# A change to a kernel

A Trainium2 kernel in raw Bass. Each change is traced through the code before it is run; then its result is given, and at the end why.

## The inputs

From the reference program:

~~~python
kernel_name = 'mk_early_fusion_d1_tok_img512_r4_22b54b'
~~~

The reference program's inputs, by name, type and shape:

~~~text
x: float32 [8, 3, 112, 112]
txt: float32 [8, 128, 128]
L0_tok_W_patch: float32 [768, 128]
L0_tok_b_patch: float32 [128]
L0_tok_pos_embed: float32 [1, 49, 128]
L0_tok_W_coord: float32 [128, 8]
L0_tok_b_coord: float32 [8]
L0_tok_W_spinor: float32 [128, 4]
L0_tok_b_spinor: float32 [4]
L0_tok_W_embed: float32 [8, 128]
L0_tok_b_embed: float32 [128]
L0_tok_ln_gamma: float32 [128]
L0_tok_ln_beta: float32 [128]
L0_tok_W_out: float32 [128, 128]
L0_tok_b_out: float32 [128]
L0_attn_W_qkv: float32 [128, 384]
L0_attn_b_qkv: float32 [384]
L0_attn_W_out: float32 [128, 128]
L0_attn_b_out: float32 [128]
L0_attn_decay_logits: float32 [8]
L0_attn_ln_g: float32 [128]
L0_attn_ln_b: float32 [128]
L0_ffn_attn_w: float32 [128, 1]
L0_ffn_attn_b: float32 [1]
L0_ffn_gate_w: float32 [128, 8]
L0_ffn_gate_b: float32 [8]
L0_ffn_w1: float32 [8, 128, 512]
L0_ffn_b1: float32 [8, 512]
L0_ffn_w2: float32 [8, 512, 128]
L0_ffn_b2: float32 [8, 128]
~~~

## The kernel

This version passes the check below. Parts that the changes do not touch are left out, as marked.

~~~python
from contextlib import ExitStack
import numpy as np
import concourse.bass as bass
from concourse import mybir
F32 = mybir.dt.float32
BF16 = mybir.dt.bfloat16
I32 = mybir.dt.int32
U32 = mybir.dt.uint32
ALU = mybir.AluOpType
ACT = mybir.ActivationFunctionType
AX_X = mybir.AxisListType.X
BATCH, CHANNELS, IMAGE, PATCH = 8, 3, 112, 16
GRID = IMAGE // PATCH
PATCHES = GRID * GRID
PATCH_DIM = CHANNELS * PATCH * PATCH
PATCH_CHUNKS = PATCH_DIM // 128
TEXT = 128
D = 128
COORDS, SPINOR = 8, 4
SPINOR_AT = 32
SEQ = PATCHES + TEXT
COLS = BATCH * SEQ
TOK_COLS = BATCH * PATCHES
TOK_HALF = TOK_COLS // 2
HEADS = 8
HEAD = D // HEADS
EXPERTS, HIDDEN, TOP = 8, 512, 2
HID_CHUNKS = HIDDEN // 128
EPS = 1e-5
PER = 2
GROUPS = BATCH // PER
GC = PER * SEQ
BANK = 512
LO = 128
HI = SEQ - LO
PAIR_COLS = 2 * SEQ + 2 * HI
MASKED = 3.0e38
UNITS = BATCH * TOP
WARM_UPS = 10
LATE_GROUPS = (1, 2, 3)
TEXT_A, TEXT_B, IMG_A, IMG_B = range(4)
SET_COLS = (BATCH // 2 * TEXT, BATCH // 2 * TEXT, TOK_HALF, TOK_HALF)
SET_AT = [sum(SET_COLS[:n]) for n in range(5)]
MATS = [("center", D), ("ones_mean", D), ("coord_spinor", D), ("pos", PATCHES), ("embed", D), ("spinor_sum", D),
# ... lines 45 to 47 left out
VECS = ["b_patch", "b_coord_spinor", "b_embed", "tok_gamma", "tok_beta", "b_tok_out", "b_q", "b_k", "b_attn_out",
        "decay", "attn_gamma", "attn_beta", "pool_w", "pool_b"]
EARLY = 6
AT = {}
for _name, _n in MATS[:EARLY] + [(_v, 1) for _v in VECS] + MATS[EARLY:]:
    AT[_name] = (sum(n for _, n in AT.values()), _n)
PARAM_COLS = sum(n for _, n in AT.values())
EARLY_COLS = AT[MATS[EARLY][0]][0]
W1_AT, W2_AT, B1_AT, B2_AT = 0, HIDDEN, 2 * HIDDEN, 2 * HIDDEN + HID_CHUNKS
EXPERT_COLS = B2_AT + 1
def build(nc, patches, text, w_patch, params, experts, out):
    ctx = ExitStack()
    with ctx:
        def sb(name, shape, dt=F32):
            return ctx.enter_context(nc.sbuf_tensor(name, shape, dt))
        def sem(name):
            return ctx.enter_context(nc.semaphore(name))
# ... lines 65 to 116 left out
        pooled = sb("pooled", [128, BATCH])
        gl = sb("gl", [PER, GROUPS, 5, EXPERTS])
        gate_idx = sb("gate_idx", [PER, GROUPS, EXPERTS], U32)
        gate_cat = sb("gate_cat", [PER, GROUPS, 2, TOP])
        gate_rows = sb("gate_rows", [PER, GROUPS, 2, PER * TOP])
        gate_all = sb("gate_all", [128, UNITS])
        expert_of = sb("expert_of", [1, UNITS], I32)
        w_slots = sb("w_slots", [128, 4, EXPERT_COLS])
        hid_slots = sb("hid_slots", [128, 2, HID_CHUNKS, SEQ])
        eo_slots = sb("eo_slots", [128, 2, SEQ])
        acc_sb = sb("acc_sb", [128, SEQ])
        w_fix = [w_slots[:, k, :] for k in range(4)]
        hid = [hid_slots[:, k, :, :] for k in range(2)]
        eo = [eo_slots[:, k, :] for k in range(2)]
        acc = acc_sb[:]
        out_sb = rden
        ps = ctx.enter_context(nc.psum_tensor("ps", [128, 8 * BANK], F32))
        def P(name):
            at, n = AT[name]
            return prm[:, at:at + n]
        def bank(k, n=GC, rows=slice(0, 128), at=0):
            return ps[rows, k * BANK + at:k * BANK + at + n]
        def gcols(t, g):
            return t[:, g * GC:(g + 1) * GC]
        def bcols(t, b):
            return t[:, b * SEQ:(b + 1) * SEQ]
        def rcols(t, b):
            return t[:, bass.ds(b * SEQ, SEQ)]
        VALUE, AV, POST_X, POST_Y = range(4, 8)
        ROW = 32
        PAIRS = HEADS // 2
        HIGH_AT = 2 * SEQ
        def row_group(j):
            return slice(ROW * j, ROW * j + ROW)
        def score_banks(n):
            two = ps[:, 2 * n * BANK:(2 * n + 2) * BANK].rearrange("p (k c) -> p k c", k=2)
            return two[:, :, 0:PAIR_COLS]
        OUT_BANKS = (AV, VALUE)
        GATE_AT = PER * SEQ
        SPREAD_AT = GATE_AT + EXPERTS
        GATE_BANKS = (VALUE, 3, POST_X, POST_X)
        SPREAD_BANKS = (VALUE, POST_Y, POST_X, POST_Y)
        def post_x(g):
            return (POST_X, POST_Y, POST_X, VALUE)[g]
        def post_y(g):
            return (POST_Y, POST_X, POST_Y, AV)[g]
        SET_BANKS = ((4, 5, 5, 4), (6, 7, 7, 6), (1, 0, 0, 1), (AV, AV, POST_Y, POST_X))
        def set_view(t, s):
            half = s % 2
            by_batch = t[:, :].rearrange("p (b l) -> p b l", b=BATCH)[:, half * BATCH // 2:(half + 1) * BATCH // 2, :]
            return by_batch[:, :, 0:PATCHES] if s >= IMG_A else by_batch[:, :, PATCHES:SEQ]
        def shaped(flat):
            return flat.rearrange("p (b l) -> p b l", b=BATCH // 2)
        def out_place(u, k):
            if isinstance(u, int) and u < 2:
                return bank(POST_Y, SEQ, at=u * SEQ)
            return bank(OUT_BANKS[k % 2], SEQ)
        def set_bank(s, which):
            if s == IMG_B and which < 2:
                return bank(AV, SET_COLS[s], at=which * SET_COLS[s])
            return bank(SET_BANKS[s][which], SET_COLS[s])
        def dense(t, s):
            return t[:, SET_AT[s]:SET_AT[s + 1]]
        def set_decay(t, s):
            part = t[:, 0:PATCHES] if s >= IMG_A else t[:, PATCHES:SEQ]
            return part.unsqueeze(1).to_broadcast([128, BATCH // 2, part.shape[1]])
        def tok_bank(a, which):
            return bank(2 * a + which, TOK_HALF)
        patch_w_loaded = sem("patch_w_loaded")
        early_params_loaded = sem("early_params_loaded")
        patches_loaded = [sem(f"patches_loaded{n}") for n in range(2)]
        params_loaded = sem("params_loaded")
        masks_ready = sem("masks_ready")
        pair_mask_ready = sem("pair_mask_ready")
        bias_v_ready = sem("bias_v_ready")
        neg_mask_ready = sem("neg_mask_ready")
        pair_decay_ready = sem("pair_decay_ready")
        q_pair_ready = [sem(f"q_pair_ready{n}") for n in range(4)]
        experts_loaded = sem("experts_loaded")
        acc_ready = sem("acc_ready")
        out_stored = sem("out_stored")
        q_elu_ready = [sem(f"q_elu_ready{n}") for n in range(4)]
        k_elu_ready = [sem(f"k_elu_ready{n}") for n in range(4)]
        k_dec_ready = [sem(f"k_dec_ready{n}") for n in range(4)]
        k_sum_ready = sem("k_sum_ready")
        qk_sum_ready = sem("qk_sum_ready")
        decay_ready = sem("decay_ready")
        gates_shifted = sem("gates_shifted")
        gate_exp_ready = sem("gate_exp_ready")
        text_loaded = [sem(f"text_loaded{n}") for n in range(2)]
        setup_act = sem("setup_act")
        ln1_centered = [sem(f"ln1_centered{n}") for n in range(4)]
        ln1_squared = [sem(f"ln1_squared{n}") for n in range(4)]
        ln1_var_done = [sem(f"ln1_var_done{n}") for n in range(4)]
        ln1_log = [sem(f"ln1_log{n}") for n in range(4)]
        ln1_rstd_ready = [sem(f"ln1_rstd_ready{n}") for n in range(4)]
        q_done = [sem(f"q_done{n}") for n in range(4)]
# ... lines 214 to 240 left out
        score_bias_ready = sem("score_bias_ready")
        pool_exp_ready = sem("pool_exp_ready")
        down_done = sem("down_done")
        up_done = sem("up_done")
        hid_ready = sem("hid_ready")
        gate_shift_ready = sem("gate_shift_ready")
        gate_logits_ready = sem("gate_logits_ready")
        eo_ready = sem("eo_ready")
        v_zeroed = sem("v_zeroed")
# ... lines 250 to 265 left out
        masked = sem("masked")
        rectified = sem("rectified")
        att_ready = sem("att_ready")
        h1_ready = sem("h1_ready")
# ... lines 270 to 276 left out
        gates_summed = sem("gates_summed")
        gate_step = [sem(f"gate_step{n}") for n in range(GROUPS)]
        gate_rows_ready = sem("gate_rows_ready")
        gate_bcast_done = sem("gate_bcast_done")
        gates_ready = sem("gates_ready")
        w_fixed = sem("w_fixed")
        block = ctx.enter_context(nc.Block())
# ... lines 284 to 313 left out
            def decay_keys(s):
                pool.wait_ge(k_elu_ready[s], 1)
                nc.gpsimd.tensor_tensor(set_view(k_dec, s), set_view(k_seq, s), set_decay(decay_k, s),
                                        ALU.mult).then_inc(k_dec_ready[s], 1)
# ... lines 318 to 341 left out
        def _(act):
            nc.scalar.dma_start(patch_in[:, 0, :, :], patches[:, 0, :, :]).then_inc(patches_loaded[0], 16)
            nc.scalar.dma_start(set_view(h, TEXT_A), text[:, 0:BATCH // 2, :]).then_inc(text_loaded[0], 16)
            nc.scalar.dma_start(set_view(h, TEXT_B), text[:, BATCH // 2:BATCH, :]).then_inc(text_loaded[1], 16)
            nc.scalar.preload_act_table_set("natural_log_exp_and_others")
            act.wait_ge(early_params_loaded, 16)
            nc.scalar.activation(lam[:, 0:1], P("decay"), ACT.Exp, scale=-1.0).then_inc(setup_act, 1)
            def square_of_set(s):
                act.wait_ge(ln1_centered[s], 1)
                nc.scalar.activation(dense(sq1, s), set_bank(s, 0), ACT.Square).then_inc(ln1_squared[s], 1)
            def log_of_set(s):
                act.wait_ge(ln1_var_done[s], 1)
                nc.scalar.activation(dense(sq1, s), set_bank(s, 1), ACT.Ln, bias=eps_col[:, 0:1])\
                    .then_inc(ln1_log[s], 1)
            def rstd_of_set(s):
                act.wait_ge(ln1_log[s], 1)
                nc.scalar.activation(dense(rstd1, s), dense(sq1, s), ACT.Exp, scale=-0.5)\
                    .then_inc(ln1_rstd_ready[s], 1)
            def q_exponent(s):
                act.wait_ge(q_done[s], 1)
                nc.scalar.activation(dense(q_exp, s), set_bank(s, 2), ACT.Exp, bias=P("b_q"))\
                    .then_inc(q_parts_ready[s], 1)
            def q_positive(s):
                nc.scalar.activation(set_view(q_seq, s), shaped(set_bank(s, 2)), ACT.Relu, bias=P("b_q"))\
                    .then_inc(q_parts_ready[s], 1)
            def q_parts(s):
                q_exponent(s)
                q_positive(s)
# ... lines 370 to 390 left out
            def manifold_bias(a):
                act.wait_ge(manifold_done, a + 1)
                nc.scalar.activation(manifold[:, a, :], tok_bank(a, 0), ACT.Identity, bias=P("b_embed"))\
                    .then_inc(manifold_ready, 1)
            def tok_square(a):
                act.wait_ge(tok_centered, a + 1)
                nc.scalar.activation(tok_sq[:, a, :], tok_bank(a, 0), ACT.Square).then_inc(tok_squared, 1)
# ... lines 398 to 427 left out
            def rectify(b):
                act.wait_ge(relu_scores_done, b + 1)
                nc.scalar.activation(s_all[b % 2][:, 2:4, :], score_banks(1), ACT.Relu).then_inc(rectified, 1)
            def den_reciprocal(g):
                act.wait_ge(den_done, g + 1)
                nc.scalar.activation(den_log[g % 2][:], bank(VALUE), ACT.Ln, bias=eps_col[:, 1:2],
                                     scale=float(HEAD) ** -0.5)\
                    .then_inc(den_log_ready, 1)
                act.wait_ge(den_log_ready, g + 1)
                nc.scalar.activation(gcols(rden, g), den_log[g % 2][:], ACT.Exp, scale=-1.0)\
                    .then_inc(rden_ready, 1)
            def square_out(g):
                act.wait_ge(out_done, g + 1)
                nc.scalar.activation(sq2[:, g % 2, :], bank(post_x(g)), ACT.Square, bias=out_stat[:, 3:4])\
                    .then_inc(out_squared, 1)
            def rstd_out(g):
                act.wait_ge(out_var_done, g + 1)
                nc.scalar.activation(sq2[:, g % 2, :], bank(post_y(g)), ACT.Ln, bias=eps_col[:, 0:1])\
                    .then_inc(out_log, 1)
                act.wait_ge(out_log, g + 1)
                nc.scalar.activation(rstd2[:, g % 2, :], sq2[:, g % 2, :], ACT.Exp, scale=-0.5)\
                    .then_inc(out_rstd_ready, 1)
            def square_h1(g):
                act.wait_ge(h1_centered, g + 1)
                nc.scalar.activation(sq2[:, g % 2, :], bank(post_y(g)), ACT.Square).then_inc(h1_squared, 1)
            def rstd_h1(g):
                act.wait_ge(h1_var_done, g + 1)
                nc.scalar.activation(sq2[:, g % 2, :], bank(post_x(g)), ACT.Ln, bias=eps_col[:, 0:1])\
                    .then_inc(h1_log, 1)
                act.wait_ge(h1_log, g + 1)
                nc.scalar.activation(rstd2[:, g % 2, :], sq2[:, g % 2, :], ACT.Exp, scale=-0.5)\
                    .then_inc(h1_rstd_ready, 1)
            def exp_pool(g):
                act.wait_ge(score_bias_ready, g + 1)
                for b in (PER * g, PER * g + 1):
                    nc.scalar.activation(bcols(pool_exp, b), bank(post_x(g), SEQ, at=(b % PER) * SEQ), ACT.Exp,
                                         bias=score_bias[:, b:b + 1], accum_out=exp_sum[:, b:b + 1])\
                        .then_inc(pool_exp_ready, 1)
            def gelu_hidden(u, k):
                if not isinstance(u, int) or u >= 2:
                    act.wait_ge(down_done, u - 1)
                for c in range(HID_CHUNKS):
                    if c % 2 == 0:
                        act.wait_ge(up_done, u * 2 + (c // 2 + 1))
                    nc.scalar.activation(hid[k % 2][:, c, :], bank(2 * (k % 2) + c // 2, SEQ, at=(c % 2) * SEQ),
                                         ACT.Gelu, bias=w_fix[k][:, B1_AT + c:B1_AT + c + 1]).then_inc(hid_ready, 1)
            def exp_gate(g):
                act.wait_ge(gate_shift_ready, g + 1)
                nc.scalar.activation(gl[:, g, 2, :], gl[:, g, 0, :], ACT.Exp, bias=gl[:, g, 1, 0:1],
                                     accum_out=gl[:, g, 1, 1:2]).then_inc(gate_exp_ready, 1)
            rectify(0)
            square_of_set(IMG_B)
            q_parts(TEXT_B)
            log_of_set(IMG_B)
            rstd_of_set(IMG_B)
            k_parts(TEXT_B)
            rectify(1)
            den_reciprocal(0)
            q_parts(IMG_B)
            k_parts(IMG_B)
            rectify(2)
            den_reciprocal(1)
            rectify(3)
            square_out(0)
            rstd_out(0)
            rectify(4)
            den_reciprocal(2)
            square_h1(0)
            rstd_h1(0)
            rectify(5)
            exp_pool(0)
            square_out(1)
            rstd_out(1)
            rectify(6)
            den_reciprocal(3)
            square_h1(1)
            rstd_h1(1)
            rectify(7)
            exp_pool(1)
            square_out(2)
            exp_gate(0)
            rstd_out(2)
            last = GROUPS - 1
            square_out(last)
            square_h1(last - 1)
            rstd_out(last)
            rstd_h1(last - 1)
            nc.scalar.preload_act_table(ACT.Gelu)
            gelu_hidden(0, 0)
            gelu_hidden(1, 1)
            square_h1(last)
            nc.scalar.preload_act_table_set("natural_log_exp_and_others")
            rstd_h1(last)
            exp_pool(last - 1)
            exp_pool(last)
            nc.scalar.preload_act_table(ACT.Gelu)
            def gelu_out(u, k):
                act.wait_ge(down_done, u + 1)
                if not isinstance(u, int) or u >= 2:
                    act.wait_ge(acc_ready, u - 1)
                if isinstance(u, int) and u == 0:
                    act.wait_ge(gate_logits_ready, GROUPS)
                nc.scalar.activation(eo[k % 2], out_place(u, k), ACT.Gelu,
                                     bias=w_fix[k][:, B2_AT:B2_AT + 1]).then_inc(eo_ready, 1)
            for k in range(2):
                gelu_hidden(k + 2, k + 2)
                gelu_out(k, k)
            gelu_out(2, 2)
            with act.Fori(1, UNITS // 4) as i:
                for k in range(4):
                    gelu_hidden(i * 4 + k, k)
                    gelu_out(i * 4 + (k - 1), (k + 3) % 4)
            gelu_out(UNITS - 1, 3)
        @block.vector
        def _(dve):
            dve.memset(eps_col[:, 0:1], EPS).then_inc(setup_vec, 1)
            dve.memset(eps_col[:, 1:2], 1e-6).then_inc(setup_vec, 1)
            dve.memset(ones[:], 1.0).then_inc(setup_vec, 1)
            dve.memset(coord_spin[:], 0.0).then_inc(setup_vec, 1)
            dve.memset(euler[:], float(np.e)).then_inc(v_zeroed, 1)
            for p in range(2):
                dve.memset(v_all[p][:], 0.0).then_inc(v_zeroed, 1)
            dve.wait_ge(setup_act, 1)
            dve.tensor_scalar(lam[:, 1:2], lam[:, 0:1], 1.0, None, ALU.add).then_inc(setup_vec, 1)
            dve.wait_ge(setup_vec, 5)
            dve.reciprocal(lam[:, 2:3], lam[:, 1:2]).then_inc(setup_vec, 1)
            dve.wait_ge(setup_vec, 6)
            dve.tensor_scalar(lam[:, 3:4], lam[:, 2:3], 0.01, 0.99, ALU.mult, ALU.add).then_inc(setup_vec, 1)
            def projection_weights():
                dve.wait_ge(params_loaded, 16)
                dve.reduce_sum(out_stat[:, 0:1], P("attn_out"), axis=AX_X).then_inc(w_out_step, 1)
                dve.tensor_scalar(pool_w128[:], ones[:, 0:128], P("pool_w"), None, ALU.mult).then_inc(w_out_step, 1)
                dve.wait_ge(w_out_step, 2)
                dve.tensor_scalar(out_stat[:, 1:2], out_stat[:, 0:1], 1.0 / D, None, ALU.mult)\
                    .then_inc(w_out_step, 1)
                dve.wait_ge(w_out_step, 3)
                dve.tensor_scalar(w_out_c[:], P("attn_out"), out_stat[:, 1:2], None, ALU.subtract)\
                    .then_inc(w_out_step, 1)
            def projection_bias():
                dve.wait_ge(v_done, 1)
                dve.tensor_tensor(out_stat[:, 3:4], P("b_attn_out"), bank(VALUE, 1, at=2 * D), ALU.subtract)\
                    .then_inc(w_out_step, 1)
            def decay_tables():
                dve.wait_ge(decay_ready, 2)
                dve.wait_ge(pair_mask_ready, 1)
                for r in range(2):
                    dve.tensor_scalar(decay_pair[:, r, :], decay_q[:], pair_mask[:, r:r + 1], float(HEAD) ** -0.5,
                                      ALU.mult, ALU.mult).then_inc(pair_decay_ready, 1)
            def pair_masks():
                dve.wait_ge(params_loaded, 16)
                dve.tensor_reduce(pair_mask[:], P("head_mask").rearrange("p (j r) -> p r j", r=2), axis=AX_X,
                                  op=ALU.add).then_inc(pair_mask_ready, 1)
# ... lines 580 to 585 left out
            def coordinates(a):
                dve.wait_ge(coords_done, a + 1)
                dve.tensor_scalar(coord_spin[0:COORDS, a, :], bank(2 * a + 1, TOK_HALF, slice(0, COORDS)),
                                  P("b_coord_spinor")[0:COORDS, :], None, ALU.add).then_inc(coords_ready, 1)
# ... lines 590 to 603 left out
            def tokens_out(a):
                dve.wait_ge(tok_out_done, a + 1)
                dve.tensor_scalar(set_view(h, IMG_A + a), shaped(tok_bank(a, 0)), P("b_tok_out"), None,
                                  ALU.add).then_inc(tok_in_h, 1)
            def normalize_set(s):
                dve.wait_ge(ln1_rstd_ready[s], 1)
                dve.tensor_tensor(set_view(xn, s), shaped(set_bank(s, 0)), shaped(dense(rstd1, s)),
                                  ALU.mult).then_inc(ln1_normed[s], 1)
            def elu_q(s):
                dve.wait_ge(q_parts_ready[s], 2)
                dve.scalar_tensor_tensor(out=set_view(q_seq, s), in0=shaped(dense(q_exp, s)), scalar=1.0,
                                         in1=set_view(q_seq, s), op0=ALU.min, op1=ALU.add).then_inc(q_elu_ready[s], 1)
# ... lines 616 to 634 left out
            def running_sums(b):
                dve.wait_ge(k_elu_ready[TEXT_A + b // 4], 1)
                dve.wait_ge(k_elu_ready[IMG_A + b // 4], 1)
                dve.tensor_tensor_scan(bcols(k_sum, b), lam[:, 3:4].to_broadcast([128, SEQ]), bcols(k_seq, b), 0.0,
                                       ALU.mult, ALU.add).then_inc(k_sum_ready, 1)
# ... lines 640 to 663 left out
            def add_value_bias(b):
                dve.wait_ge(v_done, b + 1)
                if b >= 2:
                    dve.wait_ge(av_done, b - 1)
                if b == 0:
                    dve.wait_ge(bias_v_ready, 1)
                halves = v_all[b % 2][:].rearrange("p (j r) (a c) -> p j (r a) c", r=2, a=2)[:, :, 0:4:3, :]
                dve.tensor_tensor(halves, bank(VALUE, 2 * D).rearrange("p (j r c) -> p j r c", r=2, c=HEAD),
                                  bias_v2[:].rearrange("p (j r c) -> p j r c", r=2, c=HEAD),
                                  ALU.add).then_inc(v_ready, 1)
            def mask(b):
                dve.wait_ge(mask_scores_done, b + 1)
                if b == 0:
                    dve.wait_ge(masks_ready, 3)
                dve.tensor_tensor(s_all[b % 2][:, 0:2, :], score_banks(0),
                                  mask_all[:].unsqueeze(1).to_broadcast([128, 2, PAIR_COLS]),
                                  ALU.mult).then_inc(masked, 1)
            def divide(b):
                dve.wait_ge(rden_ready, b // PER + 1)
                dve.wait_ge(av_done, b + 1)
                dve.tensor_tensor(bcols(att, b), bank(AV, SEQ), bcols(rden, b), ALU.mult).then_inc(att_ready, 1)
            def residual(g):
                dve.wait_ge(out_rstd_ready, g + 1)
                if g >= 2:
                    dve.wait_ge(h1_ready, g - 1)
                dve.scalar_tensor_tensor(out=attn_x[:, g % 2, :], in0=bank(post_x(g)), scalar=out_stat[:, 3:4],
                                         in1=rstd2[:, g % 2, :], op0=ALU.add, op1=ALU.mult).then_inc(out_mul, 1)
                dve.wait_ge(h_beta_ready, g // 2 + 1)
                dve.wait_ge(out_mul, g + 1)
                dve.scalar_tensor_tensor(out=gcols(h1, g), in0=attn_x[:, g % 2, :], scalar=P("attn_gamma"),
                                         in1=gcols(h_beta, g), op0=ALU.mult, op1=ALU.add).then_inc(h1_ready, 1)
            def normalize_h1(g):
                dve.wait_ge(h1_rstd_ready, g + 1)
                dve.tensor_tensor(gcols(xn3, g), bank(post_y(g)), rstd2[:, g % 2, :], ALU.mult).then_inc(h1_normed, 1)
            def score_shifts(g):
                two = slice(PER * g, PER * g + PER)
                dve.wait_ge(score_done, g + 1)
                dve.tensor_reduce(score_neg_max[:, two], bank(post_x(g)).rearrange("p (b l) -> p b l", b=PER),
                                  axis=AX_X, op=ALU.max, negate=True).then_inc(score_max_ready, 1)
                dve.wait_ge(score_max_ready, g + 1)
                dve.tensor_scalar(score_bias[:, two], score_neg_max[:, two], P("pool_b"), P("pool_b"), ALU.subtract,
                                  ALU.add).then_inc(score_bias_ready, 1)
            def pool_group(g):
                two = slice(PER * g, PER * g + PER)
                for b in (PER * g, PER * g + 1):
                    dve.wait_ge(pool_exp_ready, b + 1)
                    dve.scalar_tensor_tensor(out=pool_prod[:, b % 2, :], in0=bcols(xn3, b), scalar=1.0,
                                             in1=bcols(pool_exp, b), op0=ALU.mult, op1=ALU.mult,
                                             accum_out=pooled_raw[:, b:b + 1]).then_inc(pooled_step, 1)
                dve.reciprocal(exp_rsum[:, two], exp_sum[:, two]).then_inc(pooled_step, 1)
                dve.wait_ge(pooled_step, 3 * (g + 1))
                dve.tensor_tensor(pooled[:, two], pooled_raw[:, two], exp_rsum[:, two], ALU.mult)\
                    .then_inc(pooled_ready, 1)
            def gate_logits(g):
                dve.wait_ge(gate_done, g + 1)
                dve.tensor_tensor(gl[:, g, 0, :], bank(GATE_BANKS[g], EXPERTS, slice(0, PER), at=GATE_AT),
                                  P("bias_gate")[0:PER, :], ALU.add).then_inc(gate_logits_ready, 1)
                dve.wait_ge(gate_logits_ready, g + 1)
                dve.tensor_reduce(gl[:, g, 1, 0:1], gl[:, g, 0, :], axis=AX_X, op=ALU.max, negate=True)\
                    .then_inc(gate_shift_ready, 1)
            def gate_top(*groups):
                for g in groups:
                    dve.wait_ge(gate_exp_ready, g + 1)
                    if g in LATE_GROUPS:
                        dve.wait_ge(gates_summed, g - LATE_GROUPS[0] + 1)
                    dve.reciprocal(gl[:, g, 1, 2:3], gl[:, g, 1, 1:2]).then_inc(gate_step[g], 1)
                for g in groups:
                    dve.wait_ge(gate_step[g], 1)
                    dve.tensor_scalar(gl[:, g, 3, :], gl[:, g, 2, :], gl[:, g, 1, 2:3], None, ALU.mult)\
                        .then_inc(gate_step[g], 1)
                for g in groups:
                    dve.wait_ge(gate_step[g], 2)
                    dve.max(gl[:, g, 4, :], gl[:, g, 3, :]).then_inc(gate_step[g], 1)
                for g in groups:
                    dve.wait_ge(gate_step[g], 3)
                    dve.max_index(gate_idx[:, g, :], gl[:, g, 4, :], gl[:, g, 3, :]).then_inc(gate_step[g], 1)
                    dve.scalar_tensor_tensor(out=gl[:, g, 1, 3:4], in0=gl[:, g, 4, 0:1], scalar=1e-9,
                                             in1=gl[:, g, 4, 1:2], op0=ALU.add, op1=ALU.add)\
                        .then_inc(gate_step[g], 1)
                for g in groups:
                    dve.wait_ge(gate_step[g], 5)
                    dve.tensor_copy(gate_cat[:, g, 1, :], gate_idx[:, g, 0:TOP]).then_inc(gate_step[g], 1)
                    dve.reciprocal(gl[:, g, 1, 4:5], gl[:, g, 1, 3:4]).then_inc(gate_step[g], 1)
                for g in groups:
                    dve.wait_ge(gate_step[g], 7)
                    dve.tensor_scalar(gate_cat[:, g, 0, :], gl[:, g, 4, 0:TOP], gl[:, g, 1, 4:5], None, ALU.mult)\
                        .then_inc(gate_step[g], 1)
                for g in groups:
                    dve.wait_ge(gate_step[g], 8)
                    for kind in range(2):
                        dve.tensor_tensor(gate_rows[:, g, kind, :].rearrange("p (b s) -> p b s", s=TOP),
                                          P("diag")[0:PER, 0:PER * TOP].rearrange("p (b s) -> p b s", s=TOP),
                                          gate_cat[:, g, kind, :].unsqueeze(1).to_broadcast([PER, PER, TOP]),
                                          ALU.mult).then_inc(gate_rows_ready, 1)
            def shift_gates(g):
                dve.wait_ge(gate_shift_ready, g + 1)
                dve.tensor_scalar(gl[:, g, 4, :], gl[:, g, 0, :], gl[:, g, 1, 0:1], None, ALU.add)\
                    .then_inc(gates_shifted, 1)
            def sum_gates(g):
                dve.wait_ge(gate_exp_ready, g + 1)
                dve.reduce_sum(gl[:, g, 1, 1:2], gl[:, g, 2, :], axis=AX_X).then_inc(gates_summed, 1)
            def keep_gates(g):
                n = PER * TOP
                dve.wait_ge(gate_bcast_done, g + 1)
                src = SPREAD_BANKS[g]
                dve.tensor_copy(gate_all[:, g * n:(g + 1) * n], bank(src, n, at=SPREAD_AT)).then_inc(gates_ready, 1)
                dve.tensor_copy(expert_of[:, g * n:(g + 1) * n], bank(src, n, slice(0, 1), at=SPREAD_AT + n))\
                    .then_inc(gates_ready, 1)
            dve.wait_ge(v_zeroed, 3)
            projection_bias()
            add_value_bias(0)
            running_sums(0)
            running_sums(1)
            mask(0)
            normalize_set(IMG_B)
            add_value_bias(1)
            running_sums(2)
            running_sums(3)
            mask(1)
            elu_q(TEXT_B)
            divide(0)
            add_value_bias(2)
            pair_queries(TEXT_B)
            elu_k(TEXT_B)
            mask(2)
            elu_q(IMG_B)
            pair_queries(IMG_B)
            elu_k(IMG_B)
            decay_keys(IMG_B)
            divide(1)
            add_value_bias(3)
            mask(3)
            running_sums(4)
            running_sums(5)
            divide(2)
            add_value_bias(4)
            mask(4)
            residual(0)
            divide(3)
            add_value_bias(5)
            running_sums(6)
            running_sums(7)
            normalize_h1(0)
            mask(5)
            score_shifts(0)
            divide(4)
            add_value_bias(6)
            mask(6)
            residual(1)
            divide(5)
            add_value_bias(7)
            pool_group(0)
            normalize_h1(1)
            mask(7)
            score_shifts(1)
            gate_logits(0)
            divide(6)
            gate_top(0)
            pool_group(1)
            divide(7)
            residual(2)
            keep_gates(0)
            last = GROUPS - 1
            def fetch(u, k):
                if not isinstance(u, int) or u >= 4:
                    dve.wait_ge(eo_ready, u - 3)
                e = dve.value_load(expert_of[0:1, bass.ds(u, 1)], min_val=0, max_val=EXPERTS - 1)
                dve.tensor_copy(w_fix[k], expert_w[:, bass.ds(e, 1), :].rearrange("p a n -> p (a n)"))\
                    .then_inc(w_fixed, 1)
            def combine(b, u):
                dve.wait_ge(eo_ready, u + 1)
                dve.scalar_tensor_tensor(out=acc, in0=eo[0], scalar=gate_all[:, bass.ds(u, 1)],
                                         in1=rcols(h1, b), op0=ALU.mult, op1=ALU.add).then_inc(acc_ready, 1)
            def combine_last(b, u):
                dve.wait_ge(acc_ready, u)
                dve.wait_ge(eo_ready, u + 1)
                dve.scalar_tensor_tensor(out=rcols(out_sb, b), in0=eo[1], scalar=gate_all[:, bass.ds(u, 1)],
                                         in1=acc, op0=ALU.mult, op1=ALU.add).then_inc(acc_ready, 1)
                dve.wait_ge(acc_ready, u + 1)
            dve.wait_ge(experts_loaded, 16)
            dve.wait_ge(gates_ready, 2)
            fetch(0, 0)
            gate_logits(1)
            shift_gates(1)
            fetch(1, 1)
            residual(last)
            normalize_h1(last - 1)
            sum_gates(1)
            gate_top(1)
            score_shifts(last - 1)
            fetch(2, 2)
            keep_gates(1)
            fetch(3, 3)
            normalize_h1(last)
            score_shifts(last)
            pool_group(last - 1)
            gate_logits(last - 1)
            shift_gates(last - 1)
            pool_group(last)
            gate_logits(last)
            shift_gates(last)
            dve.wait_ge(gates_ready, 4)
            fetch(4, 0)
            combine(0, 0)
            fetch(5, 1)
            combine_last(0, 1)
            combine(1, 2)
            fetch(6, 2)
            sum_gates(last - 1)
            sum_gates(last)
            gate_top(last - 1, last)
            combine_last(1, 3)
            fetch(7, 3)
            keep_gates(last - 1)
            keep_gates(last)
            dve.wait_ge(gates_ready, 2 * GROUPS)
            with dve.Fori(1, UNITS // 4 - 1) as i:
                for n in range(2):
                    u = i * 4 + 2 * n
                    combine(i * 2 + n, u)
                    fetch(u + 4, 2 * n)
                    combine_last(i * 2 + n, u + 1)
                    fetch(u + 5, 2 * n + 1)
            for n in range(2):
                combine(BATCH - 2 + n, UNITS - 4 + 2 * n)
                combine_last(BATCH - 2 + n, UNITS - 3 + 2 * n)
        @block.tensor
        def _(pe):
            def mm(*args, **kw):
                return nc.tensor.matmul(*args, **kw)
            qkv = P("qkv")
            center = P("center")
            mean = P("ones_mean")
            def keep_warm(products, at):
                for _ in range(products):
                    mm(bank(at, SEQ), ones[:, 0:128], ones[:], start=True, stop=True)
# ... lines 900 to 916 left out
            def tok_center(a):
                pe.wait_ge(enh_ready, a + 1)
                mm(tok_bank(a, 0), center, x_enh[:, a, :], start=True, stop=True).then_inc(tok_centered, 1)
            def tok_variance(a):
                pe.wait_ge(tok_squared, a + 1)
                mm(tok_bank(a, 1), mean, tok_sq[:, a, :], start=True, stop=True).then_inc(tok_var_done, 1)
            def tok_project(a):
                pe.wait_ge(tok_normed, a + 1)
                mm(tok_bank(a, 0), P("tok_out"), tok_n[:, a, :], start=True, stop=True).then_inc(tok_out_done, 1)
# ... lines 926 to 931 left out
            def variance_set(s):
                pe.wait_ge(ln1_squared[s], 1)
                mm(set_bank(s, 1), mean, dense(sq1, s), start=True, stop=True).then_inc(ln1_var_done[s], 1)
# ... lines 935 to 944 left out
            pe.wait_ge(setup_vec, 3)
            keep_warm(WARM_UPS, POST_Y)
            pe.wait_ge(patch_w_loaded, 16)
            embed(0, 0, PATCH_CHUNKS)
# ... lines 949 to 966 left out
            def denominators(g):
                pe.wait_ge(qk_sum_ready, g + 1)
                pe.wait_ge(v_ready, (2, 3, 5, 7)[g])
                mm(bank(VALUE), P("block_ones"), gcols(qk_sum, g), start=True, stop=True).then_inc(den_done, 1)
            def values(b):
                if b == 0:
                    pe.wait_ge(k_parts_ready[TEXT_A], 2)
                else:
                    pe.wait_ge(v_ready, b)
                if b == 1:
                    pe.wait_ge(w_out_step, 5)
                if b in (2, 3, 5, 7):
                    pe.wait_ge(den_log_ready, (2, 3, 5, 7).index(b) + 1)
                at = b * SEQ
                mm(bank(VALUE, D), xn[:, at:at + LO], qkv[:, 2 * D:3 * D], start=True, stop=True)
                if b == 0:
                    mm(bank(VALUE, 1, at=2 * D), mean, P("b_attn_out"), start=True, stop=True)
                mm(bank(VALUE, D, at=D), xn[:, at + HI:at + SEQ], qkv[:, 2 * D:3 * D], start=True, stop=True)\
                    .then_inc(v_done, 1)
            def blank(b):
                if b == 0:
                    pe.wait_ge(neg_mask_ready, 2)
                    pe.wait_ge(tok_in_h, 2)
                else:
                    pe.wait_ge(rectified, b)
                for j in range(2, 4):
                    mm(bank(j, PAIR_COLS), ident16[:], neg_mask[:], start=True, stop=False)
            def scores(b):
                at = b * SEQ
                if b % 4 == 0:
                    pe.wait_ge(q_pair_ready[TEXT_A + b // 4], 1)
                    pe.wait_ge(q_pair_ready[IMG_A + b // 4], 1)
                    pe.wait_ge(k_dec_ready[TEXT_A + b // 4], 1)
                    pe.wait_ge(k_dec_ready[IMG_A + b // 4], 1)
                if b >= 1:
                    pe.wait_ge(masked, b)
                for j in range(PAIRS):
                    mm(bank(j, 2 * SEQ), k_dec[row_group(j), at:at + LO], q_pair[row_group(j), :, at:at + SEQ],
                       start=(j < 2), stop=(j < 2))
                for j in range(PAIRS):
                    high = mm(bank(j, 2 * HI, at=HIGH_AT), k_dec[row_group(j), at + HI:at + SEQ],
                              q_pair[row_group(j), :, at + LO:at + SEQ], start=(j < 2), stop=True)
                    if j == 1:
                        high.then_inc(mask_scores_done, 1)
                high.then_inc(relu_scores_done, 1)
            def attend(b):
                pe.wait_ge(v_ready, b + 1)
                pe.wait_ge(masked, b + 1)
                pe.wait_ge(rectified, b + 1)
                if b == 0:
                    pe.wait_ge(ln1_normed[IMG_B], 1)
                else:
                    pe.wait_ge(att_ready, b)
                p = b % 2
                for r in range(2):
                    for j in range(PAIRS):
                        mm(bank(AV, SEQ, row_group(j)), v_all[p][:, 2 * j + r, :],
                           s_all[p][:, j, r * SEQ:(r + 1) * SEQ], start=(r == 0), stop=False)
                    for j in range(PAIRS):
                        last = mm(bank(AV, HI, row_group(j), at=LO), v_all[p][:, HEADS + 2 * j + r, :],
                                  s_all[p][:, j, HIGH_AT + r * HI:HIGH_AT + (r + 1) * HI], start=False, stop=(r == 1))
                last.then_inc(av_done, 1)
            def project_out(g):
                pe.wait_ge(att_ready, PER * (g + 1))
                if g == 0:
                    pe.wait_ge(k_parts_ready[IMG_B], 2)
                elif g == GROUPS - 1:
                    pe.wait_ge(gates_ready, 2)
                mm(bank(post_x(g)), w_out_c[:], gcols(att, g), start=True, stop=True).then_inc(out_done, 1)
            def variance_out(g):
                pe.wait_ge(out_squared, g + 1)
                if g == 0:
                    pe.wait_ge(q_parts_ready[IMG_B], 2)
                elif g < GROUPS - 1:
                    pe.wait_ge(pool_exp_ready, PER * g)
                mm(bank(post_y(g)), mean, sq2[:, g % 2, :], start=True, stop=True).then_inc(out_var_done, 1)
            def center_h1(g):
                pe.wait_ge(h1_ready, g + 1)
                mm(bank(post_y(g)), center, gcols(h1, g), start=True, stop=True).then_inc(h1_centered, 1)
            def variance_h1(g):
                pe.wait_ge(h1_squared, g + 1)
                mm(bank(post_x(g)), mean, sq2[:, g % 2, :], start=True, stop=True).then_inc(h1_var_done, 1)
            def pool_scores(g):
                pe.wait_ge(h1_normed, g + 1)
                mm(bank(post_x(g)), pool_w128[:], gcols(xn3, g), start=True, stop=True).then_inc(score_done, 1)
            def gates(g):
                pe.wait_ge(pooled_ready, g + 1)
                if g == 0:
                    pe.wait_ge(v_ready, BATCH)
                elif g == 1:
                    pe.wait_ge(rectified, BATCH)
                elif g == GROUPS - 2:
                    pe.wait_ge(pool_exp_ready, PER * (g + 1))
                else:
                    pe.wait_ge(gate_logits_ready, g)
                mm(bank(GATE_BANKS[g], EXPERTS, slice(0, PER), at=GATE_AT), pooled[:, PER * g:PER * g + PER], P("gate"),
                   start=True, stop=True).then_inc(gate_done, 1)
            def spread_gates(g):
                pe.wait_ge(gate_rows_ready, 2 * (g + 1))
                if g == 0:
                    pe.wait_ge(gate_logits_ready, 1)
                elif g == 1:
                    pe.wait_ge(h1_normed, GROUPS - 1)
                elif g == GROUPS - 2:
                    pe.wait_ge(gate_logits_ready, GROUPS)
                else:
                    pe.wait_ge(eo_ready, 2)
                mm(bank(SPREAD_BANKS[g], 2 * PER * TOP, at=SPREAD_AT), ones[0:PER, 0:128],
                   gate_rows[:, g, :, :].rearrange("p k n -> p (k n)"), start=True, stop=True)\
                    .then_inc(gate_bcast_done, 1)
            values(0)
            tok_center(1)
            center_set(TEXT_B)
            tok_variance(1)
            variance_set(TEXT_B)
            tok_project(1)
            blank(0)
            scores(0)
            center_set(IMG_B)
            project_q(TEXT_B)
            project_k(TEXT_B)
            variance_set(IMG_B)
            values(1)
            blank(1)
            scores(1)
            denominators(0)
            attend(0)
            project_q(IMG_B)
            project_k(IMG_B)
            values(2)
            blank(2)
            scores(2)
            denominators(1)
            attend(1)
            values(3)
            blank(3)
            scores(3)
            project_out(0)
            attend(2)
            values(4)
            variance_out(0)
            blank(4)
            scores(4)
            denominators(2)
            attend(3)
            center_h1(0)
            values(5)
            variance_h1(0)
            blank(5)
            scores(5)
            pool_scores(0)
            project_out(1)
            attend(4)
            values(6)
            variance_out(1)
            blank(6)
            scores(6)
            denominators(3)
            attend(5)
            center_h1(1)
            values(7)
            variance_h1(1)
            blank(7)
            scores(7)
            pool_scores(1)
            project_out(2)
            gates(0)
            attend(6)
            variance_out(2)
            last = GROUPS - 1
            def up(u, k, b):
                pe.wait_ge(w_fixed, u + 1)
                if not isinstance(u, int) or u >= 2:
                    pe.wait_ge(hid_ready, u * 4 - 4)
                for c in range(HID_CHUNKS):
                    last = mm(bank(2 * (k % 2) + c // 2, SEQ, at=(c % 2) * SEQ),
                              w_fix[k][:, W1_AT + 128 * c:W1_AT + 128 * (c + 1)], rcols(xn3, b), start=True, stop=True)
                    if c % 2:
                        last.then_inc(up_done, 1)
            def down(u, k):
                pe.wait_ge(hid_ready, u * 4 + 4)
                if not isinstance(u, int) or u >= 4:
                    pe.wait_ge(eo_ready, u - 1)
                for c in range(HID_CHUNKS):
                    last = mm(out_place(u, k), w_fix[k][:, W2_AT + 128 * c:W2_AT + 128 * (c + 1)],
                              hid[k % 2][:, c, :], start=(c == 0), stop=(c == HID_CHUNKS - 1))
                last.then_inc(down_done, 1)
            attend(7)
            gates(1)
            spread_gates(0)
            project_out(last)
            center_h1(last - 1)
            variance_out(last)
            up(0, 0, 0)
            variance_h1(last - 1)
            pe.wait_ge(gate_logits_ready, 2)
            up(1, 1, 0)
            center_h1(last)
            pool_scores(last - 1)
            spread_gates(1)
            variance_h1(last)
            pe.wait_ge(gates_ready, 4)
            down(0, 0)
            down(1, 1)
            up(2, 2, 1)
            up(3, 3, 1)
            pool_scores(last)
            gates(last - 1)
            down(2, 2)
            gates(last)
            pe.wait_ge(pool_exp_ready, BATCH)
            for k in range(4):
                up(4 + k, k, 2 + k // TOP)
                down(3 + k, (k + 3) % 4)
                if k == 2:
                    spread_gates(last - 1)
                    spread_gates(last)
            with pe.Fori(2, UNITS // 4) as i:
                for k in range(4):
                    up(i * 4 + k, k, i * 2 + k // 2)
                    down(i * 4 + (k - 1), (k + 3) % 4)
            down(UNITS - 1, 3)
def _param_array(t):
    prm = np.zeros((128, PARAM_COLS), np.float32)
    def put(name, a, row=0):
        at, n = AT[name]
        a = np.asarray(a, np.float32)
        a = a[:, None] if a.ndim == 1 else a
        prm[row:row + a.shape[0], at:at + a.shape[1]] = a
    at, _ = AT["coord_spinor"]
    put("coord_spinor", t["L0_tok_W_coord"])
    prm[:, at + SPINOR_AT:at + SPINOR_AT + SPINOR] = t["L0_tok_W_spinor"]
    put("embed", t["L0_tok_W_embed"])
    put("tok_out", t["L0_tok_W_out"])
    put("qkv", t["L0_attn_W_qkv"])
    put("attn_out", t["L0_attn_W_out"])
    put("gate", t["L0_ffn_gate_w"])
    put("bias_v", np.broadcast_to(t["L0_attn_b_qkv"][2 * D:], (128, D)))
    put("bias_gate", np.broadcast_to(t["L0_ffn_gate_b"], (128, EXPERTS)))
    put("pos", t["L0_tok_pos_embed"][0].T)
    put("ones_mean", np.full((128, D), 1.0 / D))
    put("center", np.eye(D) - 1.0 / D)
    put("spinor_sum", np.ones((SPINOR, D)), SPINOR_AT)
    head_of = np.arange(D) // HEAD
    put("block_ones", head_of[:, None] == head_of[None, :])
    put("causal", np.arange(LO)[None, :] >= np.arange(128)[:, None])
    for n in range(2):
        put("causal_hi", np.arange(HI)[None, :] >= np.arange(HI)[:, None], 64 * n)
    put("position", np.broadcast_to(np.arange(SEQ), (128, SEQ)))
    put("head_mask", head_of[:, None] == np.arange(HEADS)[None, :])
    put("diag", np.repeat(np.eye(BATCH), TOP, axis=1))
    put("b_patch", t["L0_tok_b_patch"])
# ... lines 1219 to 1231 left out
    put("pool_b", np.broadcast_to(t["L0_ffn_attn_b"], (128,)))
    return prm
def kernel(**inputs):
    import concourse.bacc as _bacc
# ... lines 1236 to 1251 left out
    args = [nc.dram_tensor(k, a.shape, mybir.dt.from_np(a.dtype), kind="ExternalInput").ap()
            for k, a in arrays.items()]
    out = nc.dram_tensor("out", (D, COLS), F32, kind="ExternalOutput").ap()
    build(nc, *args, out)
    r = _run(nc, [arrays], core_ids=[0])
    return np.ascontiguousarray(r.results[0]["out"].reshape(D, BATCH, SEQ).transpose(1, 2, 0))
~~~

## The check

Each version is built for the chip and then run in the instruction-level simulator with its race detector on. The run must end, and the outputs must be finite and agree with the reference within bounds. A version can fail by a data race, a semaphore race, a deadlock, NaN or inf, wrong values, a read of memory that it has not written, or a refusal by the build. The simulator fills memory that was never written with NaN and refuses most reads of bytes that still belong to an earlier tile.

## Change 1, to the kernel above

~~~diff
--- before.py
+++ after.py
@@ -155,7 +155,7 @@
         GATE_AT = PER * SEQ
         SPREAD_AT = GATE_AT + EXPERTS
         GATE_BANKS = (VALUE, 3, POST_X, POST_X)
-        SPREAD_BANKS = (VALUE, POST_Y, POST_X, POST_Y)
+        SPREAD_BANKS = (3, POST_Y, POST_X, POST_Y)
         def post_x(g):
             return (POST_X, POST_Y, POST_X, VALUE)[g]
         def post_y(g):
@@ -168,8 +168,8 @@
         def shaped(flat):
             return flat.rearrange("p (b l) -> p b l", b=BATCH // 2)
         def out_place(u, k):
-            if isinstance(u, int) and u < 2:
-                return bank(POST_Y, SEQ, at=u * SEQ)
+            if isinstance(u, int) and u == 0:
+                return bank(POST_Y, SEQ)
             return bank(OUT_BANKS[k % 2], SEQ)
         def set_bank(s, which):
             if s == IMG_B and which < 2:
@@ -495,43 +495,39 @@
             square_h1(0)
             rstd_h1(0)
             rectify(5)
+            square_out(1)
             exp_pool(0)
-            square_out(1)
             rstd_out(1)
             rectify(6)
             den_reciprocal(3)
             square_h1(1)
             rstd_h1(1)
+            exp_gate(0)
             rectify(7)
+            square_out(2)
             exp_pool(1)
-            square_out(2)
-            exp_gate(0)
             rstd_out(2)
             last = GROUPS - 1
             square_out(last)
             square_h1(last - 1)
             rstd_out(last)
             rstd_h1(last - 1)
-            nc.scalar.preload_act_table(ACT.Gelu)
-            gelu_hidden(0, 0)
-            gelu_hidden(1, 1)
             square_h1(last)
-            nc.scalar.preload_act_table_set("natural_log_exp_and_others")
             rstd_h1(last)
             exp_pool(last - 1)
             exp_pool(last)
             nc.scalar.preload_act_table(ACT.Gelu)
+            gelu_hidden(0, 0)
+            gelu_hidden(1, 1)
             def gelu_out(u, k):
                 act.wait_ge(down_done, u + 1)
                 if not isinstance(u, int) or u >= 2:
                     act.wait_ge(acc_ready, u - 1)
-                if isinstance(u, int) and u == 0:
-                    act.wait_ge(gate_logits_ready, GROUPS)
                 nc.scalar.activation(eo[k % 2], out_place(u, k), ACT.Gelu,
                                      bias=w_fix[k][:, B2_AT:B2_AT + 1]).then_inc(eo_ready, 1)
             for k in range(2):
+                gelu_out(k, k)
                 gelu_hidden(k + 2, k + 2)
-                gelu_out(k, k)
             gelu_out(2, 2)
             with act.Fori(1, UNITS // 4) as i:
                 for k in range(4):
@@ -797,8 +793,8 @@
             running_sums(5)
             divide(2)
             add_value_bias(4)
+            residual(0)
             mask(4)
-            residual(0)
             divide(3)
             add_value_bias(5)
             running_sums(6)
@@ -808,18 +804,17 @@
             score_shifts(0)
             divide(4)
             add_value_bias(6)
+            pool_group(0)
+            residual(1)
             mask(6)
-            residual(1)
             divide(5)
             add_value_bias(7)
-            pool_group(0)
+            gate_logits(0)
             normalize_h1(1)
             mask(7)
             score_shifts(1)
-            gate_logits(0)
             divide(6)
             gate_top(0)
-            pool_group(1)
             divide(7)
             residual(2)
             keep_gates(0)
@@ -843,19 +838,20 @@
             dve.wait_ge(experts_loaded, 16)
             dve.wait_ge(gates_ready, 2)
             fetch(0, 0)
+            pool_group(1)
             gate_logits(1)
             shift_gates(1)
-            fetch(1, 1)
             residual(last)
             normalize_h1(last - 1)
+            fetch(1, 1)
+            score_shifts(last - 1)
             sum_gates(1)
             gate_top(1)
-            score_shifts(last - 1)
+            normalize_h1(last)
+            keep_gates(1)
+            score_shifts(last)
             fetch(2, 2)
-            keep_gates(1)
             fetch(3, 3)
-            normalize_h1(last)
-            score_shifts(last)
             pool_group(last - 1)
             gate_logits(last - 1)
             shift_gates(last - 1)
@@ -1030,8 +1026,6 @@
                 pe.wait_ge(att_ready, PER * (g + 1))
                 if g == 0:
                     pe.wait_ge(k_parts_ready[IMG_B], 2)
-                elif g == GROUPS - 1:
-                    pe.wait_ge(gates_ready, 2)
                 mm(bank(post_x(g)), w_out_c[:], gcols(att, g), start=True, stop=True).then_inc(out_done, 1)
             def variance_out(g):
                 pe.wait_ge(out_squared, g + 1)
@@ -1054,7 +1048,7 @@
                 if g == 0:
                     pe.wait_ge(v_ready, BATCH)
                 elif g == 1:
-                    pe.wait_ge(rectified, BATCH)
+                    pe.wait_ge(gates_ready, 2)
                 elif g == GROUPS - 2:
                     pe.wait_ge(pool_exp_ready, PER * (g + 1))
                 else:
@@ -1064,7 +1058,7 @@
             def spread_gates(g):
                 pe.wait_ge(gate_rows_ready, 2 * (g + 1))
                 if g == 0:
-                    pe.wait_ge(gate_logits_ready, 1)
+                    pe.wait_ge(rectified, BATCH)
                 elif g == 1:
                     pe.wait_ge(h1_normed, GROUPS - 1)
                 elif g == GROUPS - 2:
@@ -1108,8 +1102,8 @@
             blank(4)
             scores(4)
             denominators(2)
+            center_h1(0)
             attend(3)
-            center_h1(0)
             values(5)
             variance_h1(0)
             blank(5)
@@ -1122,15 +1116,15 @@
             blank(6)
             scores(6)
             denominators(3)
+            center_h1(1)
             attend(5)
-            center_h1(1)
             values(7)
             variance_h1(1)
+            gates(0)
             blank(7)
             scores(7)
             pool_scores(1)
             project_out(2)
-            gates(0)
             attend(6)
             variance_out(2)
             last = GROUPS - 1
@@ -1145,36 +1139,38 @@
                         last.then_inc(up_done, 1)
             def down(u, k):
                 pe.wait_ge(hid_ready, u * 4 + 4)
-                if not isinstance(u, int) or u >= 4:
+                if not isinstance(u, int) or u >= 3:
                     pe.wait_ge(eo_ready, u - 1)
                 for c in range(HID_CHUNKS):
                     last = mm(out_place(u, k), w_fix[k][:, W2_AT + 128 * c:W2_AT + 128 * (c + 1)],
                               hid[k % 2][:, c, :], start=(c == 0), stop=(c == HID_CHUNKS - 1))
                 last.then_inc(down_done, 1)
             attend(7)
-            gates(1)
             spread_gates(0)
             project_out(last)
+            keep_warm(3, 2)
             center_h1(last - 1)
             variance_out(last)
+            variance_h1(last - 1)
             up(0, 0, 0)
-            variance_h1(last - 1)
+            gates(1)
+            center_h1(last)
+            pool_scores(last - 1)
+            variance_h1(last)
             pe.wait_ge(gate_logits_ready, 2)
             up(1, 1, 0)
-            center_h1(last)
-            pool_scores(last - 1)
             spread_gates(1)
-            variance_h1(last)
+            pool_scores(last)
             pe.wait_ge(gates_ready, 4)
+            keep_warm(8, POST_Y)
             down(0, 0)
+            up(2, 2, 1)
             down(1, 1)
-            up(2, 2, 1)
             up(3, 3, 1)
-            pool_scores(last)
+            pe.wait_ge(pool_exp_ready, BATCH)
             gates(last - 1)
             down(2, 2)
             gates(last)
-            pe.wait_ge(pool_exp_ready, BATCH)
             for k in range(4):
                 up(4 + k, k, 2 + k // TOP)
                 down(3 + k, (k + 3) % 4)
~~~

### Trace

1. Hunks in order.
   - `SPREAD_BANKS[0]` goes from VALUE (4) to bank 3.
   - `out_place`: only u=0 stays in POST_Y (7). u=1 goes to `OUT_BANKS[1]` = VALUE, columns 0:177.
   - ACT: `square_out(1)` and `square_out(2)` precede `exp_pool(0)` and `exp_pool(1)`. `exp_gate(0)` precedes `rectify(7)`. `gelu_hidden(0)` and `gelu_hidden(1)` follow `exp_pool(last)`, and two table preloads go. The `gate_logits_ready` wait in `gelu_out` goes, and `gelu_out(k)` now precedes `gelu_hidden(k+2)`.
   - DVE: `residual(0)`, `residual(1)`, `pool_group(0)`, `gate_logits(0)`, `pool_group(1)`, the fetches, `normalize_h1(last)`, `keep_gates(1)` and the score shifts move.
   - PE waits: `project_out(last)` loses `gates_ready` 2. `gates(1)` waits for it instead of `rectified` 8, and `spread_gates(0)` waits `rectified` 8.
   - PE order: `center_h1(0)`, `center_h1(1)`, `gates(0)` and the tail move. `down` waits on `eo_ready` from u=3. Two `keep_warm` calls and a moved `pool_exp_ready` wait complete it.

2. Sizes. SEQ=177, GC=354, GATE_AT=354, SPREAD_AT=362, so a spread of 8 columns ends at 370, inside 512. `keep_warm` writes 177 columns from `ones`, in the form already used at start. All operands are legal.

3. Can `residual(0)` before `mask(4)` close a cycle? It needs `out_rstd_ready` 1. PE issues `variance_out(0)` before `blank(4)`, and ACT runs `rstd_out(0)` before `rectify(4)`. `mask(3)` and `add_value_bias(3)` come earlier. `center_h1(0)` then waits `h1_ready` 1. `denominators(2)` before it needs `v_ready` 5, given by `add_value_bias(4)`, ahead of `residual(0)`. `add_beta` is not shown, so its waits are not judged. No printed cycle.

4. Batches 5 to 7. `project_out(1)` needs `att_ready` 4 (`divide(3)`), then ACT `square_out(1)`. `exp_pool(0)` needs `score_shifts(0)`, after `mask(5)`. `variance_out(1)` writes bank 6, which `exp_pool(0)` reads, and `pe.wait_ge(pool_exp_ready, PER * g)` = 2 holds it. DVE `pool_group(0)` and `residual(1)` then finish before `mask(6)` with no need of scores(6). `center_h1(1)` waits `h1_ready` 2 and is met.

5. `gates(0)` before `blank(7)`: `pooled_ready` 1 is available, and `v_ready` 8 comes from `add_value_bias(7)`, which DVE runs before `gate_logits(0)`. `values(7)` has been issued already. ACT `exp_gate(0)` waits `gate_shift_ready` 1, which needs only `gates(0)`, so `rectify(7)` is reached. `normalize_h1(1)` needs `variance_h1(1)`, issued before `gates(0)`. No deadlock.

6. Does `project_out(last)` into bank 4 meet `gate_logits(0)` without its old wait? `spread_gates(0)` precedes it on PE and waits `gate_rows_ready` 2. That follows `gate_top(0)`, which needs `gate_exp_ready`, hence `gate_shift_ready`, hence `gate_logits_ready` 1. `keep_gates(0)` no longer reads bank 4. Closed.

7. Bank 3. Scores(7) is read by `rectify(7)`, and `spread_gates(0)` waits `rectified` 8. `keep_gates(0)` reads, then `gates(1)` waits `gates_ready` 2. `gate_logits(1)` reads, then `pe.wait_ge(gate_logits_ready, 2)` stands before `up(1,1,0)`. `keep_warm(3, 2)` uses bank 2, also after `rectified` 8. Every handover is guarded.

8. The middle tail.
   - `variance_h1(2)` writes bank 6 after `h1_ready` 3.
   - `gates(1)` needs `pool_group(1)`, right after `fetch(0)`. `gate_logits(1)` then `residual(3)` give `center_h1(3)` its `h1_ready` 4.
   - `normalize_h1(2)` gives `pool_scores(2)`, and `variance_h1(3)` needs ACT `square_h1(3)`, no longer behind Gelu.
   - `fetch(1)` gives `up(1)`. `score_shifts(2)`, `sum_gates(1)` and `gate_top(1)` give `spread_gates(1)`; the Pool exponent for group 1 is not shown.
   - `normalize_h1(3)` precedes `keep_gates(1)`, so `pool_scores(3)` is reached before PE waits `gates_ready` 4. It writes bank 4 after `rstd_h1(3)` through `h1_normed` 4.

9. sq2 and rstd2 slots: `square_h1(2)` rewrites slot 0 after `h1_ready` 3, which follows `rstd_out(2)`. `square_h1(3)` rewrites slot 1 after `h1_ready` 4, which follows `rstd_out(3)`. `rstd_h1(3)` writes rstd2 slot 1 after `residual(3)`. These hold.

10. Bank 7: `spread_gates(1)` waits `h1_normed` 3, `keep_warm(8, POST_Y)` waits `gates_ready` 4, and `down(0)` follows on PE. `spread_gates(3)` waits `eo_ready` 2, after `gelu_out(0)`.

11. Bank 4 for `down(1)`: `exp_pool(3)` and `score_shifts(3)` read it, yet `pool_exp_ready` 8 is waited only later. Is the write ordered? `down` waits `hid_ready` 8, incremented by `gelu_hidden(1)`, issued on ACT after `exp_pool(last)`. The Trainium skill's PSUM page makes ScalarE a strict FIFO and says engine-attached updates fire on completion. `exp_pool(3)` itself waited `score_bias_ready` 4, so the DVE read is covered. Would the detector accept order across two semaphores of one engine? The passing code already relies on this for PE: `rectify(2)` overwrites `s_all[0]`, which `attend(0)` read, under `relu_scores_done` 3 alone, from a later matmul. The same treatment for ACT is likely, though not shown by a line. `rstd_h1(3)` read bank 4 before `pool_scores(3)`. This stays the one soft spot.

12. Bank reuse in the loop. `down(2)` writes AV; its last reader `normalize_h1(3)` is covered by `h1_normed` 4. `down(3)` writes bank 4 after `eo_ready` 2, covering `gelu_out(1)`: the new `u >= 3`. `down(4)` writes AV after `eo_ready` 3. `hid[0]` is rewritten by `gelu_hidden(2)` after `down_done` 1, and `hid[1]` by `gelu_hidden(3)` after `down_done` 2.

13. Tail liveness. PE runs down(0), up(2) (`hid_ready` 4, `w_fixed` 3), down(1), up(3), gates(2), down(2), gates(3). ACT runs hidden 0 and 1, out 0, hidden 2, out 1, hidden 3, out 2; the last needs `acc_ready` 1 from `combine(0, 0)`, reached after `gate_logits(3)` and `fetch(4)` on `eo_ready` 1. `gates(3)` needs `pooled_ready` 4 and `gate_logits_ready` 3, both independent of out 2. up(6) needs `fetch(6)` on `eo_ready` 3, before `gate_top`. down(5) needs `eo_ready` 4, whose `acc_ready` 2 precedes. The final Fori trips up to u=15 are unchanged.

14. The removed `gate_logits_ready` 4 wait in `gelu_out(0)`: it reads bank 7, while gate logits 2 and 3 are in bank 6. `spread_gates(2)` still waits 4. Nothing needs it. Gelu is preloaded after the last Exp, so the tables match.

15. Weighing: no cycle or unguarded bank appears. The riskiest access is `down(1)` into bank 4, closed by `pe.wait_ge(hid_ready, u * 4 + 4)` with ACT's FIFO. The forecast is a pass, with a data race as the leftover risk.

Verdict before the run: it passes the check (chance of passing: 77 in 100).

### Result

The version passed the check.

## Why change 1 passed

A near version failed with a data race:

~~~text
PsumBankConflict: PSUM bank conflict (core 0): Activation READ(ps) and the earlier PE WRITE(ps) both use PSUM bank 7, partitions 0-31, and nothing orders them: the earlier instruction is PE instruction #334 and engine Activation is only synchronized with PE instructions through #326.
Prior Instruction I-1599 :  PE Matmult out=[dt.float32@ps_set+3761:[[4096, 128], [1, 177]]] in=[dt.float32@hid_slots_set+1239:[[1416, 128], [1, 177]], dt.float32@w_slots_set+1925:[[4116, 128], [1, 128]]] start_tensor_calc=False stop_tensor_calc=True tile_size=(128, 128) tile_position=(0, 0)  update:S[down_done]++1
[cut]
~~~

From that version to this one:

~~~diff
--- before.py
+++ after.py
@@ -169,6 +169,6 @@
             return flat.rearrange("p (b l) -> p b l", b=BATCH // 2)
         def out_place(u, k):
-            if isinstance(u, int) and u < 2:
-                return bank(POST_Y, SEQ, at=u * SEQ)
+            if isinstance(u, int) and u == 0:
+                return bank(POST_Y, SEQ)
             return bank(OUT_BANKS[k % 2], SEQ)
         def set_bank(s, which):
@@ -1140,5 +1140,5 @@
             def down(u, k):
                 pe.wait_ge(hid_ready, u * 4 + 4)
-                if not isinstance(u, int) or u >= 4:
+                if not isinstance(u, int) or u >= 3:
                     pe.wait_ge(eo_ready, u - 1)
                 for c in range(HID_CHUNKS):
~~~

The place most easily broken is the handover between PE and ACT at `down(0)` and `down(1)`. ACT now runs `gelu_out(k, k)` before `gelu_hidden(k + 2, k + 2)`. `gelu_out(0)` waits only `down_done` 1, while PE goes on to `up(2)` and `down(1)`.

In the near version `u < 2` still put `down(1)` in bank 7 at column 177. The message's offset 3761 is 7*512 + 177. ACT was synchronized through #326. Four matmuls of `up(2)` and four of `down(1)` give #334, so #326 is likely the last matmul of `down(0)`, and the Activation read is likely `gelu_out(0)`. Its columns are disjoint from the write, but the message's rule goes by bank and partitions. The Trainium skill's PSUM page agrees: bank × quadrant, not address.

The passing kernel before the change also had both in bank 7. There `gelu_hidden(2)` stood first and waited `up_done` 5, from `up(2)`, which PE issued after `down(1)`.

Now `u == 0` sends `down(1)` to bank 4, whose earlier ACT reader `exp_pool(last)` precedes `gelu_hidden(1)`, behind `hid_ready` 8. Since `down(3)` uses bank 4 too, `u >= 3` makes it wait `eo_ready` 2, the end of `gelu_out(1)`. Its `hid_ready` 16 already comes from `gelu_hidden(3)`, which ACT runs after `gelu_out(1)`, so the added wait repeats an order that ACT's queue gives. The effect of dropping only that wait is not run.

On a chip. No chip run of this version is shown, and a pass in the simulator leaves that open.

The trace in hindsight. The forecast was right, but the central risk was not worked out. Step 11 covered the deciding access, bank 4 for `down(1)` behind `hid_ready` 8. Step 12 credits `eo_ready` 2 for `down(3)`, but did not see that `hid_ready` 16 already follows `gelu_out(1)`. No step asked what the new `gelu_out` order would do to two outputs in bank 7, or named the `up_done` 5 order that had protected them.

Step 11 is false at "under `relu_scores_done` 3 alone": before `rectify(2)`, ACT also runs `q_parts(IMG_B)`, whose `q_exponent` has `act.wait_ge(q_done[s], 1)`, and PE calls `project_q(IMG_B)` after `attend(0)`. Its argument about the detector was a guess by analogy; the pass settles that doubt for the simulator.

Steps 3 and 8 rested on left-out lines, `add_beta` and Pool's exponent.

To carry over. When a reader is moved ahead of another instruction on its engine, list the waits of the instruction it used to follow, and check whether one of them kept its PSUM bank apart from a later matmul, even one that writes other columns.
